# A change to a kernel

A Trainium2 kernel in raw Bass. Each change is traced through the code before it is run; then its result is given, and at the end why.

## The inputs

From the reference program:

~~~python
kernel_name = 'mk_adj_preln_d4_adj_r2_5cfa3b'
~~~

The reference program's inputs, by name, type and shape:

~~~text
x: float32 [8, 1024, 128]
adj: int32 [8, 1024, 1024]
L0_gnn_W: float32 [256, 128]
L0_gnn_b: float32 [128]
L1_gnn_W: float32 [128, 128]
L1_gnn_a: float32 [256, 1]
L2_gnn_W: float32 [128, 128]
L2_gnn_a: float32 [256, 1]
L3_gnn_Wq: float32 [128, 128]
L3_gnn_bq: float32 [128]
L3_gnn_Wk: float32 [128, 128]
L3_gnn_bk: float32 [128]
L3_gnn_Wv: float32 [128, 128]
L3_gnn_bv: float32 [128]
L3_gnn_Wo: float32 [128, 128]
L3_gnn_bo: float32 [128]
~~~

## The kernel

This version passes the check below. Parts that the changes do not touch are left out, as marked.

~~~python
import concourse.bass as bass
from concourse import mybir
from contextlib import ExitStack
F32 = mybir.dt.float32
BF16 = mybir.dt.bfloat16
FP8 = mybir.dt.float8e4
I32 = mybir.dt.int32
U32 = mybir.dt.uint32
ALU = mybir.AluOpType
ACT = mybir.ActivationFunctionType
AX = mybir.AxisListType.X
B, N, C = 8, 1024, 128
P = 128
T = N // P
# ... lines 15 to 38 left out
SLOTS = 5
# ... lines 40 to 45 left out
class Count:
    def __init__(self, sem, per):
        self.sem, self.per = sem, per
    def of(self, g, n):
        return g * self.per + n
    def before(self, g, n):
        return g * self.per + (n - self.per)
def not_first(g):
    return not isinstance(g, int) or g > 0
class Chain:
    def __init__(self, count, g, n=0):
        self.sem, self.count, self.g, self.n = count.sem, count, g, n
# ... lines 58 to 61 left out
def build(nc, x, adj, W0, b0, W1, a1, W2, a2, Wq, bq, Wk, bk, Wv, bv, Wo, bo, out):
    ctx = ExitStack()
    with ctx:
        def sb(name, shape, dt=F32):
            return ctx.enter_context(nc.sbuf_tensor(name, shape, dt))
        def sem(name):
            return ctx.enter_context(nc.semaphore(name))
# ... lines 69 to 71 left out
        identb = sb("identb", [P, P], BF16)
        ones = sb("ones", [P, P])
        onesb = sb("onesb", [P, P], BF16)
        wbase = sb("wbase", [P, NW])
        wbit = sb("wbit", [P, 2, WB], I32)
        identbig = sb("identbig", [P, P], BF16)
        ones3 = sb("ones3", [3, N], BF16)
        zrow = sb("zrow", [1, C])
        w0 = sb("w0", [P, 2, C])
        b0r = sb("b0r", [1, C])
        wadd = [sb("wadd1", [P, C + 2]), sb("wadd2", [P, C + 2])]
        aadd = [sb("aadd1", [P, 2]), sb("aadd2", [P, 2])]
        wsrc = [sb("wsrc1", [P, P]), sb("wsrc2", [P, P])]
        wdst = [sb("wdst1", [P, P]), sb("wdst2", [P, P])]
        wT = sb("wT", [P, 4, C])
# ... lines 87 to 93 stand in the diff
        adjk = sb("adjk", [P, 2, N], I32)
        word = sb("word", [P, 2, NW])
        key = sb("key", [P, 2, NW])
        wtop = sb("wtop", [P, 2, 8 * ROUNDS])
        wint = sb("wint", [P, 2, 2, 8 * ROUNDS], I32)
        bits = sb("bits", [P, 2, 2, 8 * ROUNDS * WB], I32)
        key2 = sb("key2", [P, 2, 8 * ROUNDS * WB])
        vals = sb("vals", [P, 2, 8 * ROUNDS])
        idx = sb("idx", [P, 2, T, S], U32)
        rows = sb("rows", [P, 2, S * C])
        agg = sb("agg", [P, 2, C])
        aggT = sb("aggT", [P, C])
        lnA = sb("lnA", [P, T, 12])
        xB = sb("xB", [P, T, C])
        outT = sb("outT", [P, 2, N])
# ... lines 109 to 148 left out
        rdh = sb("rdh", [P, NG, T // 2, 2 * GH])
        ps = ctx.enter_context(nc.psum_tensor("ps", [P, 8, HALF], F32))
        hscr = [nc.dram_tensor(f"hscr{n}", (N + 1, C), F32).ap() for n in range(2)]
        def banks(b):
            return ps[:, b:b + 2, :].rearrange("p b n -> p (b n)")
        def bankb(b):
            return ps[:, b, :].bitcast(BF16)
        ABANK = 7
        OUTB = 4
        MXB = 5
        CS = 2 * (C + 2)
        s_wload = sem("s_wload")
        s_const = sem("s_const")
        s_setpe = sem("s_setpe")
        s_setdve = sem("s_setdve")
# ... lines 164 to 170 stand in the diff
        h_stored = count("h_stored", 16)
        hTA_full = count("hTA_full", 2)
        abank_act = count("abank_act", 2 + T)
        abank_dve = count("abank_dve", T)
        idx_ready = count("idx_ready", T)
        gathered = [count("gath0", 16 * S * T // 2), count("gath1", 16 * S * T // 2)]
        rows_used = count("rows_used", T)
        aggT_full = count("aggT_full", T)
        l0_full = count("l0_full", T)
        ch_lnA = count("ch_lnA", LN_STEPS)
        list_steps = count("list_steps", T * TK)
        adjm_loaded = [count("adjm0", 16 * T // 2), count("adjm1", 16 * T // 2)]
        mb_made = count("mb_made", T)
        mT_full = count("mT_full", T)
        mT_made = count("mT_made", T)
# ... lines 186 to 243 left out
                both(g + 1, 0, g + 2, g + 3)
            both(B - 3, (B - 3) % 2, B - 2, B - 1)
            both(B - 2, (B - 2) % 2, B - 1, None)
            both(B - 1, (B - 1) % 2, None, None)
        @block.sync
        def _(sp):
            row = lambda v: v.rearrange("(a n) -> a n", a=1)
            col = lambda v: v.rearrange("(n a) -> n a", a=1)
            loads = [
                (w0[:, :, :], W0.rearrange("(t p) n -> p t n", t=2)), (b0r[:, :], row(b0)),
                (wadd[0][:, 0:C], W1), (wadd[1][:, 0:C], W2),
                (aadd[0][:, 0:1], a1[0:P, :]), (aadd[0][:, 1:2], a1[P:2 * P, :]),
                (aadd[1][:, 0:1], a2[0:P, :]), (aadd[1][:, 1:2], a2[P:2 * P, :]),
                (wnat[:, 0, :], Wq), (wnat[:, 1, :], Wk), (wnat[:, 2, :], Wv), (wnat[:, 3, :], Wo),
                (bqk[:, 0:1], col(bq)), (bqk[:, 1:2], col(bk)),
# ... lines 259 to 269 stand in the diff
                elif not_first(g):
                    sp.wait_ge(list_steps.sem, list_steps.before(g, 2 * TK * (PAIRS - 1) + 2 * 3))
                apart(sp)
                for u in range(2):
                    t = 2 * q + u
                    sp.dma_start(adjk[:, u, :], adj[g, t * P:(t + 1) * P, :]).then_inc(adjk_loaded[u].sem, 16)
            def store_h(g, par):
                sp.wait_ge(hA_ready.sem, hA_ready.of(g, 1))
                sp.dma_start(hscr[par][0:N, :].rearrange("(t p) c -> p t c", p=P), hA[:, :, :]).then_inc(h_stored.sem, 16)
            def load_stacks(g):
                sp.wait_ge(pv_full.sem, pv_full.of(g, 2 * len(ADD_TILES)))
                apart(sp)
                for h in range(H):
                    for n, (side, part) in enumerate(PART_ORDER):
                        if h == 0 and n < 4:
                            sp.wait_ge(qk_act.sem, qk_act.of(g, n + 1))
                        elif h == 0:
                            sp.wait_ge(qk_dve.sem, qk_dve.of(g, n - 1))
                        stack = (stackq, stackk)[side]
                        for m, term in enumerate(TERMS):
                            if term[side] == part:
                                sp.dma_start(stack[m * D:(m + 1) * D, h, :],
                                             parts[h * D:(h + 1) * D, side, part, :]).then_inc(stacked[h].sem, 16)
                    sp.dma_start(stackk[KQ:KS, h, :], ones3[:, :]).then_inc(stacked[h].sem, 16)
            def store(g):
# ... lines 295 to 301 stand in the diff
                sp.wait_ge(s_const, 1)
                for b in range(2):
# ... lines 304 to 325 stand in the diff
        @block.gpsimd
        def _(pool):
            pool.memset(ident[:, :], 0.0).then_inc(s_ready, 1)
            pool.memset(zrow[:, :], 0.0).then_inc(s_const, 1)
            pool.iota(wbase[:, :].bitcast(I32), pattern=[[-2 ** WB, NW]], base=2 ** WB * NW, channel_multiplier=0).then_inc(s_ready, 1)
            pool.wait_ge(s_ready, 2)
            pool.affine_select(out=ident[:, :], in_=ident[:, :], compare_op=ALU.not_equal, fill=1.0,
                               base=0, pattern=[[-1, P]], channel_multiplier=1).then_inc(s_ready, 1)
            pool.wait_ge(s_zero, 32)
            def gather(g, par):
                for t in range(T):
                    pool.wait_ge(idx_ready.sem, idx_ready.of(g, t + 1))
                    if t == 0:
                        pool.wait_ge(h_stored.sem, h_stored.of(g, 16))
                    if t >= 2:
                        pool.wait_ge(rows_used.sem, rows_used.of(g, t - 1))
                    elif not_first(g):
                        pool.wait_ge(rows_used.sem, rows_used.before(g, T - 1 + t))
                    apart(pool)
                    for k in range(S):
                        pool.indirect_dma_start(
                            out=rows[:, t % 2, k * C:(k + 1) * C], out_offset=None, in_=hscr[par][:, :],
                            in_offset=bass.IndirectOffsetOnAxis(ap=idx[:, par, t, k:k + 1], axis=0),
                        ).then_inc(gathered[t % 2].sem, 16)
            def both(g, par, a, n):
                if a is not None:
                    gather(a, 1 - par)
            graphs(pool, lambda a, n: gather(a, 0), both)
        @block.vector
        def _(dve):
# ... lines 356 to 392 left out
            def layernorm_rows(ch, src, st):
                mean, var = st[:, :, 6:7], st[:, :, 7:8]
                w, r, q = st[:, :, 8:9], st[:, :, 9:10], st[:, :, 10:11]
                for t in range(T):
                    last = V.bn_stats(st[:, t, 0:6], src[:, t, :])
# ... lines 398 to 403 left out
                dve.wait_ge(ch.sem, ch.next())
                V.tensor_scalar(w, var, EPS, None, ALU.add).then_inc(ch.sem, 1)
                dve.wait_ge(ch.sem, ch.next())
                V.tensor_scalar(r.bitcast(I32), w.bitcast(I32), -0.5, float(0x5f3759df), ALU.mult, ALU.add).then_inc(ch.sem, 1)
                dve.wait_ge(ch.sem, ch.next())
                for _ in range(NEWTON):
                    V.tensor_tensor(q, r, r, ALU.mult).then_inc(ch.sem, 1)
                    dve.wait_ge(ch.sem, ch.next())
                    V.scalar_tensor_tensor(out=q, in0=q, scalar=-0.5, in1=w, op0=ALU.mult, op1=ALU.mult).then_inc(ch.sem, 1)
                    dve.wait_ge(ch.sem, ch.next())
                    V.scalar_tensor_tensor(out=r, in0=q, scalar=1.5, in1=r, op0=ALU.add, op1=ALU.mult).then_inc(ch.sem, 1)
                    dve.wait_ge(ch.sem, ch.next())
            def layernorm(src, dst, st):
                for t in range(T):
# ... lines 418 to 428 stand in the diff
                    dve.wait_ge(hTA_full.sem, hTA_full.before(g, 2))
                ch = Chain(ch_lnA, g)
                layernorm_rows(ch, src, lnA)
                layernorm(src, hA, lnA).then_inc(ch.sem, 1)
                dve.wait_ge(ch.sem, ch.next())
                V.tensor_scalar(hA[:, :, :], hA[:, :, :], 0.0, None, ALU.max).then_inc(hA_ready.sem, 1)
            def eight_by_eight(ch, top, keys):
                for r in range(ROUNDS):
                    for u in range(2):
                        dve.wait_ge(ch.sem, ch.next())
                        apart(dve)
                        V.max(top[:, u, 8 * r:8 * r + 8], keys[:, u, :]).then_inc(ch.sem, 1)
                    if r < ROUNDS - 1:
                        for u in range(2):
# ... lines 443 to 445 left out
            def list_words(g, q):
# ... lines 447 to 464 left out
            def list_top(g, q):
                eight_by_eight(Chain(list_steps, g, 2 * (q * TK + 4)), wtop, key)
            def list_places(g, q, par):
# ... lines 468 to 491 left out
                for u in range(2):
                    dve.wait_ge(ch.sem, ch.next())
                    V.tensor_scalar(idx[:, par, 2 * q + u, :], vals[:, u, 0:S], -1.0, float(N), ALU.mult,
                                    ALU.add).then_inc(idx_ready.sem, 1)
            def lists(g, q, par):
                list_words(g, q)
                list_top(g, q)
                list_places(g, q, par)
            def reduce_rows(g, t):
                dve.wait_ge(gathered[t % 2].sem, gathered[t % 2].of(g, 16 * S * (t // 2 + 1)))
                if t >= 2:
                    dve.wait_ge(aggT_full.sem, aggT_full.of(g, t - 1))
                else:
                    if not_first(g):
# ... lines 506 to 523 stand in the diff
                dve.wait_ge(idx_ready.sem, idx_ready.of(g, T))
                V.tensor_scalar(ecol[:, :], idx[:, par, :, 0], float(N), None, ALU.is_equal).then_inc(ch_mb.sem, 1)
            def empties_row(g):
                if not_first(g):
                    dve.wait_ge(pv_full.sem, pv_full.before(g, 2 * len(ADD_TILES)))
                dve.wait_ge(erow_full.sem, erow_full.of(g, 1))
                V.tensor_copy(erow[:, :], bankb(ABANK)[0:1, :]).then_inc(erow_ready.sem, 1)
            def empties_nan(g):
                if not_first(g):
                    dve.wait_ge(xo_ready.sem, xo_ready.before(g, 1))
                ch = Chain(ch_mb, g)
                dve.wait_ge(ch.sem, ch.next())
                V.tensor_scalar(nancol[:, :], ecol[:, :], HUGE, HUGE, ALU.mult, ALU.mult).then_inc(ch.sem, 1)
                dve.wait_ge(ch.sem, ch.next())
                V.tensor_scalar(nancol[:, :], nancol[:, :], 0.0, None, ALU.mult).then_inc(ch.sem, 1)
                dve.wait_ge(ch.sem, ch.next())
            def norm_rows_B(g, l):
                if l == 0:
                    dve.wait_ge(abank_dve.sem, abank_dve.of(g, T))
                else:
                    dve.wait_ge(x_ready.sem, x_ready.of(g, l))
                layernorm_rows(Chain(ch_lnB, g, l * LN_STEPS), xA if l == 0 else xB, lnB)
            def norm_B(g, l):
                if l > 0:
                    dve.wait_ge(hT_full.sem, hT_full.of(g, l))
                elif not_first(g):
                    dve.wait_ge(out_evac.sem, out_evac.before(g, NG))
                    dve.wait_ge(otr_full.sem, otr_full.before(g, 2))
                ch = Chain(ch_lnB, g, (l + 1) * LN_STEPS - 1)
                layernorm(xA if l == 0 else xB, xn, lnB).then_inc(ch.sem, 1)
# ... lines 554 to 601 left out
            def add_out(g, l):
# ... lines 603 to 612 left out
                if l == 0:
# ... lines 614 to 624 left out
                    V.scalar_tensor_tensor(out=xB[:, :, :], in0=y.rearrange("p (t c) -> p t c", t=T), scalar=-1.0,
                                           in1=xB[:, :, :], op0=ALU.add, op1=ALU.add).then_inc(x_ready.sem, 1)
                else:
                    for t0, t1, pv in pvs:
                        for t in range(t0, t1):
                            last = V.scalar_tensor_tensor(out=xB[:, t, :], in0=pv[:, t - t0, 0:C],
                                                          scalar=rden[:, t:t + 1], in1=xB[:, t, :],
                                                          op0=ALU.mult, op1=ALU.add)
                    last.then_inc(x_ready.sem, 1)
            def qkv(g):
                for n in range(2):
                    dve.wait_ge(qk_act.sem, qk_act.of(g, n + 1))
                    V.scalar_tensor_tensor(out=qkr[:, n, :], in0=banks(2 - 2 * n), scalar=bqk[:, n:n + 1],
                                           in1=parts[:, n, 0, :], op0=ALU.add, op1=ALU.subtract).then_inc(qk_dve.sem, 1)
                dve.wait_ge(v_full.sem, v_full.of(g, 1))
                for n in range(2):
                    last = V.tensor_tensor(vaug[:, 4 * n:4 * n + 4, :, 0:D],
                                           ps[:, MXB + n, :].rearrange("p (t h d) -> p t h d", t=4, h=H),
                                           bvb[:, :].rearrange("p (a h d) -> p a h d", a=1, h=H).broadcast_to([P, 4, H, D]), ALU.add)
                last.then_inc(v_ready.sem, 1)
# ... lines 645 to 651 stand in the diff
                            v = hh * T + t
                            dve.wait_ge(mx_full.sem, mx_full.of(g, v + 1))
                            apart(dve)
                            V.tensor_tensor_reduce(
                                out=junk[:, v % 2, :], in0=banks(2 * (v % 2)), in1=mb[:, t, :], scale=1.0,
                                scalar=-HUGE, op0=ALU.add, op1=ALU.max, accum_out=mxp[:, 0, hh, t:t + 1]).then_inc(mx_used.sem, 1)
                        else:
                            for n in range(2):
                                u = MX0 + (((grp - 1) * GH + hh) * T + t) * 2 + n
                                dve.wait_ge(mx_full.sem, mx_full.of(g, u + 1))
                                apart(dve)
                                V.tensor_tensor_reduce(
# ... lines 664 to 670 stand in the diff
                V.tensor_tensor(neg, mxp[:, 0, :, :], mxp[:, 1 if grp else 0, :, :], ALU.max).then_inc(ch.sem, 1)
                dve.wait_ge(ch.sem, ch.next())
                V.tensor_scalar(m3[:, :, :, 0], neg, -1.0, None, ALU.mult).then_inc(ch.sem, 1)
                dve.wait_ge(ch.sem, ch.next())
                V.scalar_tensor_tensor(out=r, in0=neg, scalar=-1.0, in1=m3[:, :, :, 0], op0=ALU.mult, op1=ALU.subtract).then_inc(ch.sem, 1)
                dve.wait_ge(ch.sem, ch.next())
                V.tensor_copy(m3[:, :, :, 1], r).then_inc(ch.sem, 1)
                dve.wait_ge(ch.sem, ch.next())
                V.tensor_tensor(m3[:, :, :, 2], r, m3[:, :, :, 1], ALU.subtract).then_inc(m_ready.sem, 1)
            def normalise(g):
                ch = Chain(ch_o, g)
                by_tile = att.rearrange("p (i t h d) -> p i t h d", i=2, t=T // 2, h=H)
                for half in range(2):
                    dve.wait_ge(otr_full.sem, otr_full.of(g, half + 1))
                    den = banks(2 * half).rearrange("p (a d) -> p a d", d=D * 2)[:, :, D]
                    V.reciprocal(rdh[:, 2 * half:2 * half + 2, :, :].rearrange("p g t q -> p (g t q)"), den).then_inc(ch.sem, 1)
                    dve.wait_ge(ch.sem, ch.next())
                    for grp in range(2 * half, 2 * half + 2):
                        o = ps[:, grp, :].rearrange("p (t h i d) -> p t h i d", t=T // 2, h=GH, i=2)
                        rd = rdh[:, grp, :, :].rearrange("p t (h i a) -> p t h i a", h=GH, a=1)
                        for ih in range(2):
                            last = V.tensor_tensor(by_tile[:, ih, :, grp * GH:(grp + 1) * GH, :], o[:, :, :, ih, 0:D],
                                                   rd[:, :, :, ih, :].broadcast_to([P, T // 2, GH, D]), ALU.mult)
                    last.then_inc(att_ready.sem, 1)
            def last_residual(g):
                dve.wait_ge(y3_full.sem, y3_full.of(g, 1))
                for t in range(T):
                    last = V.scalar_tensor_tensor(out=xo[:, t, :], in0=banks(0)[:, t * C:(t + 1) * C],
                                                  scalar=nancol[:, t:t + 1], in1=xB[:, t, :], op0=ALU.add, op1=ALU.add)
                last.then_inc(xo_ready.sem, 1)
            def stages(g, par, a, n):
                def beside(what, *args):
                    if a is not None:
                        what(a, *args)
                def ahead(what, *args):
# ... lines 706 to 721 stand in the diff
                add_max(g, 1)
# ... lines 723 to 767 stand in the diff
                empties_nan(a)
            graphs(dve, first, stages)
        @block.scalar
        def _(act):
            A = act
            def evac_hA(g):
                for n in range(2):
                    act.wait_ge(hTA_full.sem, hTA_full.of(g, n + 1))
                    if n == 0:
                        if not_first(g):
                            act.wait_ge(l0_full.sem, l0_full.before(g, T))
                    A.activation(hTA[:, n * HALF:(n + 1) * HALF], ps[:, ABANK, :], ACT.Copy).then_inc(abank_act.sem, 1)
            def evac_agg(g, t):
                act.wait_ge(aggT_full.sem, aggT_full.of(g, t + 1))
                if t >= 1:
                    act.wait_ge(l0_full.sem, l0_full.of(g, t))
                A.activation(aggT[:, :], ps[:, ABANK, 0:P], ACT.Copy).then_inc(abank_act.sem, 1)
            def mask(g, t):
                if t == 0 and not_first(g):
                    act.wait_ge(mx_used.sem, mx_used.before(g, MXN))
                act.wait_ge(adjm_loaded[t % 2].sem, adjm_loaded[t % 2].of(g, 16 * (t // 2 + 1)))
                if t == 0 and not_first(g):
                    act.wait_ge(mT_full.sem, mT_full.before(g, T))
                A.activation(mb[:, t, :], adjm[:, t % 2, :], ACT.Copy, bias=-BIG, scale=BIG).then_inc(mb_made.sem, 1)
            def load_mask(g, t):
                if t >= 2:
                    act.wait_ge(mb_made.sem, mb_made.of(g, t - 1))
                elif not_first(g):
                    act.wait_ge(mb_made.sem, mb_made.before(g, T - 1 + t))
                apart(act)
                act.dma_start(adjm[:, t % 2, :], adj[g, t * P:(t + 1) * P, :]).then_inc(adjm_loaded[t % 2].sem, 16)
            def mask_T(g, jt):
                act.wait_ge(mT_full.sem, mT_full.of(g, jt + 1))
                apart(act)
                A.activation(mT[:, jt, :], bankb(jt % 2), ACT.Copy, scale=1.0 / BIG,
                             saturate=False).then_inc(mT_made.sem, 1)
            def take_x(g):
# ... lines 805 to 812 stand in the diff
                A.activation(hT[:, :], banks(0), ACT.Relu).then_inc(hT_ready.sem, 1)
            def add_evac(g, l):
                act.wait_ge(proj_full.sem, proj_full.of(g, l + 1))
                for n, (t0, t1) in enumerate(ADD_TILES):
                    m = t1 - t0
                    last = A.activation(haug[:, t0:t1, 0:C + 2], ps[:, 2 + n, 0:m * (C + 2)].rearrange(
                        "p (t c) -> p t c", t=m), ACT.Copy)
                last.then_inc(proj_act.sem, 1)
                act.wait_ge(ns_full.sem, ns_full.of(g, l + 1))
                if l == 0:
                    if not_first(g):
                        act.wait_ge(o_stored.sem, o_stored.before(g, 16))
                A.activation(NS, banks(0), ACT.Copy).then_inc(ns_ready.sem, 1)
                act.wait_ge(cs_full.sem, cs_full.of(g, l + 1))
                A.activation(colsum[:, :], ps[0:1, OUTB, CS:CS + AW], ACT.Copy).then_inc(cs_ready.sem, 1)
            def add_exp(g, l):
                for jt in range(T):
                    n = l * T + jt
                    act.wait_ge(z_ready.sem, z_ready.of(g, n + 1))
                    kw = dict(bias=dcs[:, 1, jt:jt + 1]) if l else {}
                    A.activation(PT[:, jt, :], Z[:, jt % 2, :], ACT.Exp, **kw).then_inc(pt_ready.sem, 1)
# ... lines 834 to 844 left out
            def max_rows(g, grp):
                act.wait_ge(m3_full.sem, m3_full.of(g, grp + 1))
                for hh in range(GH):
                    A.activation(stackq[KQ:KS, grp * GH + hh, :], bankb(MXB)[32 * hh:32 * hh + 3, :],
# ... lines 849 to 852 left out
            def exps(g, grp, beside_half):
                for k in range(T):
                    n = grp * T + k
                    for m in range(GH):
                        act.wait_ge(st_full.sem, st_full.of(g, 2 * n + m + 1))
                        if n >= 2 and m == 0:
                            act.wait_ge(pv3_done.sem, pv3_done.of(g, n - 1))
                        A.activation(PT3[:, n % 2, 2 * m:2 * m + 2, :], ps[:, 2 * m:2 * m + 2, :],
                                     ACT.Exp).then_inc(p_ready.sem, 1)
                        if k == 0 and m == 0 and grp > 0:
                            out_copy(g, grp - 1)
                        beside_half(2 * k + m)
            def att_evac(g):
                act.wait_ge(attT_full.sem, attT_full.of(g, 1))
                A.activation(attT, banks(MXB), ACT.Copy).then_inc(attT_ready.sem, 1)
            def stages(g, par, a, n):
                def beside(what, *args):
                    if a is not None:
                        what(a, *args)
                take_x(g)
                relu_T(g, 0)
# ... lines 874 to 882 stand in the diff
                add_evac(g, 1)
                beside(evac_agg, 2)
                add_exp(g, 1)
                beside(evac_agg, 3)
                relu_T(g, 2)
                qk_evac(g)
# ... lines 889 to 900 stand in the diff
                def masks(half):
                    k = half // 2
                    if half % 2:
                        beside(mask, k)
                    elif 1 <= k < T - 1:
                        beside(load_mask, k + 1)
                exps(g, 3, masks)
                out_copy(g, 3)
                att_evac(g)
            def first(a, n):
                load_mask(a, 0)
                load_mask(a, 1)
                evac_hA(a)
                for t in range(T):
# ... lines 915 to 917 left out
                for t in range(T):
                    evac_agg(a, t)
            graphs(act, first, stages)
        @block.tensor
        def _(pe):
# ... lines 923 to 935 left out
            def trans_hA(g):
                pe.wait_ge(hA_ready.sem, hA_ready.of(g, 1))
                for n in range(2):
                    if n == 0:
                        if not_first(g):
                            pe.wait_ge(erow_ready.sem, erow_ready.before(g, 1))
                    else:
                        pe.wait_ge(abank_act.sem, abank_act.of(g, 1))
                    for t in range(4 * n, 4 * n + 4):
                        last = pe.transpose(ps[:, ABANK, (t % 4) * P:(t % 4 + 1) * P], hA[:, t, :], ident[:, :])
                    last.then_inc(hTA_full.sem, 1)
            def agg_T(g, t):
# ... lines 948 to 950 left out
                else:
                    pe.wait_ge(abank_dve.sem, abank_dve.of(g, t))
                pe.transpose(ps[:, ABANK, 0:P], agg[:, t % 2, :], ident[:, :]).then_inc(aggT_full.sem, 1)
            def agg_out(g, t):
                pe.wait_ge(abank_act.sem, abank_act.of(g, 3 + t))
                o = ps[:, ABANK, P:2 * P]
# ... lines 957 to 959 left out
            def agg_tile(g, t):
                agg_T(g, t)
                agg_out(g, t)
            def erow_T(g):
                pe.wait_ge(ch_mb.sem, ch_mb.of(g, 1))
                pe.wait_ge(abank_dve.sem, abank_dve.of(g, T))
                for t in range(T):
                    last = pe.transpose(bankb(ABANK)[0:1, t * P:(t + 1) * P], ecol[:, t:t + 1], identb[:, :])
# ... lines 968 to 978 left out
            def trans_x(g, l):
                pe.wait_ge(ch_lnB.sem, ch_lnB.of(g, (l + 1) * LN_STEPS))
                if l == 0:
                    if not_first(g):
                        pe.wait_ge(xo_ready.sem, xo_ready.before(g, 1))
# ... lines 984 to 993 left out
                    pe.wait_ge(x_ready.sem, x_ready.of(g, 1))
                for n in range(2):
                    last = M(ps[:, MXB + n, :], wdst[l][:, :], hT[:, n * HALF:(n + 1) * HALF], start=True, stop=True)
                last.then_inc(d_full.sem, 1)
                for n, (t0, t1) in enumerate(ADD_TILES):
                    for t in range(t0, t1):
                        o = ps[:, 2 + n, (t - t0) * (C + 2):(t - t0 + 1) * (C + 2)]
                        last = M(o, hT[:, t * P:(t + 1) * P], wadd[l][:, :], start=True, stop=True)
                last.then_inc(proj_full.sem, 1)
                for n in range(2):
                    last = M(ps[:, n, :], wsrc[l][:, :], hT[:, n * HALF:(n + 1) * HALF], start=True, stop=True)
                last.then_inc(ns_full.sem, 1)
            def add_colsum(g, l):
                pe.wait_ge(proj_act.sem, proj_act.of(g, l + 1))
# ... lines 1008 to 1018 stand in the diff
                    pe.wait_ge(mT_made.sem, mT_made.of(g, T))
                for jt in range(T):
                    if jt >= 2:
                        pe.wait_ge(z_ready.sem, z_ready.of(g, l * T + jt - 1))
                    for n in range(2):
                        o = ps[:, 2 * (jt % 2) + n, :]
                        M(o, onesb[0:3, :], c3row[:, n * HALF:(n + 1) * HALF], start=True, stop=False)
                        last = M(o, identbig[:, :], mT[:, jt, n * HALF:(n + 1) * HALF], start=False, stop=True)
                    last.then_inc(bias_full.sem, 1)
            def add_pv(g, l):
                pe.wait_ge(z_ready.sem, z_ready.of(g, (l + 1) * T))
                pe.wait_ge(pt_ready.sem, pt_ready.of(g, (l + 1) * T))
                pe.wait_ge(cs_ready.sem, cs_ready.of(g, l + 1))
                for n, (t0, t1) in enumerate(ADD_TILES):
# ... lines 1033 to 1075 left out
            def max_rows(g, grp):
# ... lines 1077 to 1079 left out
                for hh in range(GH):
                    for t in range(T):
                        last = pe.transpose(bankb(MXB)[32 * hh:32 * hh + 3, t * P:(t + 1) * P], m3[:, hh, t, 0:3],
                                            identb[:, :])
                last.then_inc(m3_full.sem, 1)
            def attend(g, grp, beside_slot):
                def scores(k, m, slot):
# ... lines 1087 to 1091 left out
                    for ih in range(2):
# ... lines 1093 to 1098 left out
                        beside_slot(slot + ih)
# ... lines 1100 to 1108 left out
                for k in range(T):
                    scores(k, 0, SLOTS * k)
                    if k > 0:
                        sums(k - 1)
                    beside_slot(SLOTS * k + 2)
                    scores(k, 1, SLOTS * k + 3)
# ... lines 1115 to 1117 left out
            def project(g):
                for half in range(2):
                    pe.wait_ge(out_evac.sem, out_evac.of(g, 2 * half + 2))
                    if half == 0:
                        pe.wait_ge(p_ready.sem, p_ready.of(g, NG * T * 2))
                    for grp in range(2 * half, 2 * half + 2):
# ... lines 1124 to 1126 left out
                    if half == 1:
# ... lines 1128 to 1133 left out
                for t in range(T):
                    last = pe.transpose(ps[:, MXB + t // 4, (t % 4) * P:(t % 4 + 1) * P], att[:, t * P:(t + 1) * P],
                                        ident[:, :])
                last.then_inc(attT_full.sem, 1)
                pe.wait_ge(attT_ready.sem, attT_ready.of(g, 1))
                for t in range(T):
                    o = ps[:, t // 4, (t % 4) * P:(t % 4 + 1) * P]
                    last = M(o, attT[:, t * P:(t + 1) * P], wT[:, 3, :], start=False, stop=(t % 4 == 3))
                last.then_inc(y3_full.sem, 1)
            def stages(g, par, a, n):
                def beside(what, *args):
                    if a is not None:
                        what(a, *args)
                trans_x(g, 0)
                add_proj(g, 0)
# ... lines 1149 to 1163 stand in the diff
                trans_x(g, 2)
                qkv(g)
                beside(agg_tile, 4)
# ... lines 1167 to 1180 stand in the diff
                project(g)
            def first(a, n):
                trans_hA(a)
                for t in range(T):
                    agg_tile(a, t)
                erow_T(a)
            graphs(pe, first, stages)
_INS = ['x', 'adj', 'L0_gnn_W', 'L0_gnn_b', 'L1_gnn_W', 'L1_gnn_a', 'L2_gnn_W', 'L2_gnn_a', 'L3_gnn_Wq', 'L3_gnn_bq',
        'L3_gnn_Wk', 'L3_gnn_bk', 'L3_gnn_Wv', 'L3_gnn_bv', 'L3_gnn_Wo', 'L3_gnn_bo']
def kernel(**inputs):
    import numpy as np
    import concourse.bacc as bacc
    from concourse.bass_utils import run_bass_kernel_spmd
    nc = bacc.Bacc("TRN2", target_bir_lowering=False, num_devices=1)
    arrays, args = {}, []
    for name in _INS:
        a = np.ascontiguousarray(inputs[name])
        arrays[f"in_{name}"] = a
        args.append(nc.dram_tensor(f"in_{name}", a.shape, mybir.dt.from_np(a.dtype), kind="ExternalInput").ap())
    args.append(nc.dram_tensor("out_x", (B, N, C), F32, kind="ExternalOutput").ap())
    build(nc, *args)
    return run_bass_kernel_spmd(nc, [arrays], core_ids=[0]).results[0]["out_x"]
~~~

## The check

Each version is built for the chip and then run in the instruction-level simulator with its race detector on. The run must end, and the outputs must be finite and agree with the reference within bounds. A version can fail by a data race, a semaphore race, a deadlock, NaN or inf, wrong values, a read of memory that it has not written, or a refusal by the build. The simulator fills memory that was never written with NaN and refuses most reads of bytes that still belong to an earlier tile.

## Change 1, to the kernel above

~~~diff
--- before.py
+++ after.py
@@ -87,7 +87,7 @@
         bqk = sb("bqk", [P, 2])
         bvb = sb("bvb", [P, C])
         bor = sb("bor", [1, C])
-        x0 = sb("x0", [P, T, C])
+        x0 = sb("x0", [P, 2, T, C])
         xA = sb("xA", [P, T, C])
         hA = sb("hA", [P, T, C])
         hTA = sb("hTA", [P, N])
@@ -164,7 +164,6 @@
         s_setact = sem("s_setact")
         s_zero = sem("s_zero")
         s_ready = sem("s_ready")
-        s_early = sem("s_early")
         x_loaded = count("x_loaded", 16)
         adjk_loaded = [count("adjk0", 16 * T // 2), count("adjk1", 16 * T // 2)]
         hA_ready = count("hA_ready", 1)
@@ -259,11 +258,11 @@
                 (bvb[:, :], row(bv).broadcast_to([P, C])), (bor[:, :], row(bo)),
             ]
             assert len(loads) == LOADS
-            def load_x(g):
-                if not_first(g):
-                    sp.wait_ge(abank_dve.sem, abank_dve.before(g, T))
+            def load_x(g, par, done):
+                if done is not None:
+                    sp.wait_ge(abank_dve.sem, abank_dve.of(done, T))
                 apart(sp)
-                sp.dma_start(x0[:, :, :], x[g, :, :].rearrange("(t p) c -> p t c", p=P)).then_inc(x_loaded.sem, 16)
+                sp.dma_start(x0[:, par, :, :], x[g, :, :].rearrange("(t p) c -> p t c", p=P)).then_inc(x_loaded.sem, 16)
             def load_adj(g, q):
                 if q > 0:
                     sp.wait_ge(list_steps.sem, list_steps.of(g, 2 * TK * (q - 1) + 2 * 3))
@@ -295,7 +294,7 @@
                 sp.wait_ge(xo_ready.sem, xo_ready.of(g, 1))
                 sp.dma_start(out[g, :, :].rearrange("(t p) c -> p t c", p=P), xo).then_inc(o_stored.sem, 16)
             def first(a, n):
-                load_x(a)
+                load_x(a, 0, None)
                 load_adj(a, 0)
                 for dst, src in loads:
                     sp.dma_start(dst, src).then_inc(s_wload, 16)
@@ -304,22 +303,21 @@
                     sp.dma_start(hscr[b][N:N + 1, :], zrow[:, :]).then_inc(s_zero, 16)
                 store_h(a, 0)
                 load_adj(a, 1)
-                sp.dma_start(xB[:, :, :], x[n, :, :].rearrange("(t p) c -> p t c", p=P)).then_inc(s_early, 16)
+                load_x(n, 1, None)
                 for q in range(2, PAIRS):
                     load_adj(a, q)
                 store_h(n, 1)
                 for q in range(PAIRS):
                     load_adj(n, q)
-                load_x(n)
             def both(g, par, a, n):
                 if n is not None:
+                    load_x(n, par, g)
                     for q in range(PAIRS - 1):
                         load_adj(n, q)
                 load_stacks(g)
                 if n is not None:
+                    store_h(n, par)
                     load_adj(n, PAIRS - 1)
-                    load_x(n)
-                    store_h(n, par)
                 store(g)
             graphs(sp, first, both)
             sp.wait_ge(o_stored.sem, 16 * B)
@@ -418,11 +416,9 @@
                     last = V.tensor_scalar(dst[:, t, :], src[:, t, :], st[:, t, 6:7], st[:, t, 9:10],
                                            ALU.subtract, ALU.mult)
                 return last
-            def norm_A(g, src):
-                if src is xB:
-                    dve.wait_ge(s_early, 16)
-                else:
-                    dve.wait_ge(x_loaded.sem, x_loaded.of(g, 16))
+            def norm_A(g, par):
+                src = x0[:, par, :, :]
+                dve.wait_ge(x_loaded.sem, x_loaded.of(g, 16))
                 if not_first(g):
                     dve.wait_ge(h_stored.sem, h_stored.before(g, 16))
                 if not_first(g):
@@ -506,18 +502,16 @@
                         dve.wait_ge(aggT_full.sem, aggT_full.before(g, T - 1 + t))
                 V.tensor_reduce(out=agg[:, t % 2, :], in_=rows[:, t % 2, :].rearrange("p (k c) -> p c k", k=S),
                                 axis=AX, op=ALU.max).then_inc(rows_used.sem, 1)
-            def finish_rows(g, t):
+            def finish_rows(g, t, par):
                 dve.wait_ge(l0_full.sem, l0_full.of(g, t + 1))
-                if t == 0:
-                    dve.wait_ge(x_loaded.sem, x_loaded.of(g, 16))
                 if t == 0 and not_first(g):
                     dve.wait_ge(x_taken.sem, x_taken.before(g, 1))
-                V.scalar_tensor_tensor(out=xA[:, t, :], in0=ps[:, ABANK, P:2 * P], scalar=0.0, in1=x0[:, t, :],
+                V.scalar_tensor_tensor(out=xA[:, t, :], in0=ps[:, ABANK, P:2 * P], scalar=0.0, in1=x0[:, par, t, :],
                                        op0=ALU.max, op1=ALU.add).then_inc(abank_dve.sem, 1)
-            def reduce_step(g, t):
+            def reduce_step(g, t, par):
                 reduce_rows(g, t)
                 if t >= 1:
-                    finish_rows(g, t - 1)
+                    finish_rows(g, t - 1, par)
             def mark_empties(g, par):
                 if not_first(g):
                     dve.wait_ge(erow_full.sem, erow_full.before(g, 1))
@@ -645,7 +639,7 @@
                 for n in range(2):
                     dve.wait_ge(qk_act.sem, qk_act.of(g, 3 + n))
                     V.tensor_tensor(parts[:, n, 2, :], qkr[:, n, :], parts[:, n, 1, :], ALU.subtract).then_inc(qk_dve.sem, 1)
-            def head_max(g, grp, after_head):
+            def head_max(g, grp):
                 for hh in range(GH):
                     for t in range(T):
                         if grp == 0:
@@ -664,7 +658,6 @@
                                     out=junk[:, 0, n * HALF:(n + 1) * HALF], in0=ps[:, MXB + n, :],
                                     in1=mb[:, t, n * HALF:(n + 1) * HALF], scale=1.0, scalar=-HUGE, op0=ALU.add,
                                     op1=ALU.max, accum_out=mxp[:, n, hh, t:t + 1]).then_inc(mx_used.sem, 1)
-                    after_head(hh)
                 ch = Chain(ch_m, g, 4 * grp)
                 neg, r = mneg[:, 0, :, :], mneg[:, 1, :, :]
                 dve.wait_ge(mx_used.sem, mx_used.of(g, MX0 + grp * GH * T * 2))
@@ -706,16 +699,21 @@
                     if n is not None:
                         what(n, *args)
                 norm_B(g, 0)
-                beside(reduce_rows, 0)
+                if not_first(g):
+                    beside(reduce_rows, 0)
+                    beside(reduce_rows, 1)
                 add_max(g, 0)
-                beside(reduce_rows, 1)
+                if not not_first(g):
+                    beside(reduce_rows, 0)
                 add_row(g, 0)
                 add_logits(g, 0)
+                if not not_first(g):
+                    beside(reduce_rows, 1)
                 ahead(lists, 0, par)
-                beside(finish_rows, 0)
+                beside(finish_rows, 0, 1 - par)
                 beside(reduce_rows, 2)
                 add_out(g, 0)
-                beside(finish_rows, 1)
+                beside(finish_rows, 1, 1 - par)
                 norm_rows_B(g, 1)
                 norm_B(g, 1)
                 beside(reduce_rows, 3)
@@ -723,45 +721,43 @@
                 add_row(g, 1)
                 add_logits(g, 1)
                 ahead(lists, 1, par)
-                beside(finish_rows, 2)
+                beside(finish_rows, 2, 1 - par)
                 beside(reduce_rows, 4)
                 add_out(g, 1)
-                beside(finish_rows, 3)
+                beside(finish_rows, 3, 1 - par)
                 norm_rows_B(g, 2)
                 norm_B(g, 2)
                 beside(reduce_rows, 5)
                 qkv(g)
-                beside(finish_rows, 4)
-                beside(reduce_rows, 6)
-                beside(finish_rows, 5)
-                head_max(g, 0, lambda hh: None)
-                ahead(list_words, 2)
-                ahead(list_top, 2)
-                head_max(g, 1, lambda hh: None)
-                ahead(list_places, 2, par)
-                head_max(g, 2, lambda hh: beside(reduce_step, 7) if hh == 0 else None)
-                beside(finish_rows, 7)
+                beside(finish_rows, 4, 1 - par)
+                head_max(g, 0)
+                beside(reduce_step, 6, 1 - par)
+                head_max(g, 1)
+                beside(reduce_step, 7, 1 - par)
+                head_max(g, 2)
+                beside(finish_rows, 7, 1 - par)
                 beside(mark_empties, 1 - par)
-                head_max(g, 3, lambda hh: None)
-                ahead(norm_A, x0)
+                ahead(norm_A, par)
+                head_max(g, 3)
                 beside(empties_row)
+                ahead(lists, 2, par)
                 ahead(lists, 3, par)
                 normalise(g)
                 beside(norm_rows_B, 0)
                 last_residual(g)
                 beside(empties_nan)
             def first(a, n):
-                norm_A(a, x0)
+                norm_A(a, 0)
                 lists(a, 0, 0)
                 prepare_weights()
                 for q in range(1, PAIRS):
                     lists(a, q, 0)
-                norm_A(n, xB)
-                for t in range(T):
-                    reduce_step(a, t)
+                norm_A(n, 1)
+                for t in range(T):
+                    reduce_step(a, t, 0)
                     if t % 2 == 0:
                         lists(n, t // 2, 1)
-                finish_rows(a, T - 1)
+                finish_rows(a, T - 1, 0)
                 mark_empties(a, 0)
                 norm_rows_B(a, 0)
                 empties_row(a)
@@ -805,8 +801,6 @@
                 act.wait_ge(abank_dve.sem, abank_dve.of(g, T))
                 if not_first(g):
                     act.wait_ge(xo_ready.sem, xo_ready.before(g, 1))
-                else:
-                    act.wait_ge(hA_ready.sem, hA_ready.of(1, 1))
                 A.activation(xB[:, :, :], xA[:, :, :], ACT.Copy).then_inc(x_taken.sem, 1)
             def relu_T(g, l):
                 act.wait_ge(hT_full.sem, hT_full.of(g, l + 1))
@@ -874,9 +868,12 @@
                 add_evac(g, 0)
                 for t in range(T):
                     mask_T(g, t)
+                beside(evac_hA)
+                if not_first(g):
+                    beside(evac_agg, 0)
                 add_exp(g, 0)
-                beside(evac_hA)
-                beside(evac_agg, 0)
+                if not not_first(g):
+                    beside(evac_agg, 0)
                 add_elu(g)
                 beside(evac_agg, 1)
                 relu_T(g, 1)
@@ -889,12 +886,11 @@
                 beside(evac_agg, 4)
                 beside(evac_agg, 5)
                 max_rows(g, 0)
-                beside(evac_agg, 6)
                 beside(load_mask, 0)
                 beside(load_mask, 1)
-                exps(g, 0, lambda half: None)
+                exps(g, 0, lambda half: beside(evac_agg, 6) if half == 3 else None)
                 max_rows(g, 1)
-                exps(g, 1, lambda half: beside(evac_agg, 7) if half == 11 else None)
+                exps(g, 1, lambda half: beside(evac_agg, 7) if half == 3 else None)
                 max_rows(g, 2)
                 exps(g, 2, lambda half: None)
                 max_rows(g, 3)
@@ -1008,11 +1004,12 @@
                 for jt in range(T):
                     last = M(ps[0:1, OUTB, CS:CS + AW], ones[:, 0:1], haug[:, jt, :], start=(jt == 0), stop=(jt == T - 1))
                 last.then_inc(cs_full.sem, 1)
-            def add_bias(g, l):
+            def c_rows(g, l):
                 pe.wait_ge(c_ready.sem, c_ready.of(g, l + 1))
                 for t in range(T):
                     last = pe.transpose(bankb(MXB)[0:3, t * P:(t + 1) * P], c3[:, t, 0:3], identb[:, :])
                 last.then_inc(c3_full.sem, 1)
+            def add_bias(g, l):
                 pe.wait_ge(c3row_ready.sem, c3row_ready.of(g, l + 1))
                 pe.wait_ge(ns_ready.sem, ns_ready.of(g, l + 1))
                 if l == 0:
@@ -1149,15 +1146,20 @@
                 add_colsum(g, 0)
                 for t in range(T):
                     mask_T(g, t)
+                c_rows(g, 0)
+                beside(trans_hA)
+                if not_first(g):
+                    beside(agg_tile, 0)
                 add_bias(g, 0)
-                beside(trans_hA)
-                beside(agg_tile, 0)
+                if not not_first(g):
+                    beside(agg_tile, 0)
                 add_pv(g, 0)
                 beside(agg_tile, 1)
                 trans_x(g, 1)
                 add_proj(g, 1)
                 add_colsum(g, 1)
                 beside(agg_tile, 2)
+                c_rows(g, 1)
                 add_bias(g, 1)
                 add_pv(g, 1)
                 beside(agg_tile, 3)
@@ -1167,14 +1169,13 @@
                 beside(agg_tile, 5)
                 first_scores(g)
                 max_rows(g, 0)
-                beside(agg_tile, 6)
                 def maxima(grp, slot):
                     if slot < GH * T * 2:
                         next_scores(g, grp + 1, slot)
-                    if grp == 1 and slot == SLOTS * 5 + 4:
-                        beside(agg_T, 7)
-                    if grp == 1 and slot == SLOTS * 6 + 4:
-                        beside(agg_out, 7)
+                    if grp < 2 and slot == 4:
+                        beside(agg_T, 6 + grp)
+                    if grp < 2 and slot == 12:
+                        beside(agg_out, 6 + grp)
                 for grp in range(NG - 1):
                     attend(g, grp, lambda slot: maxima(grp, slot))
                 attend(g, NG - 1, lambda slot: beside(erow_T) if slot == 2 * SLOTS else None)
~~~

### Trace

1. The hunks in order.
 - `x0` becomes `[P, 2, T, C]`.
 - `s_early` is removed.
 - `load_x(g, par, done)` writes `x0[:, par]` and waits on `abank_dve.of(done, T)`.
 - SP `first` loads graph 1 into half 1 instead of `xB`. SP `both` puts `load_x` first and `store_h` before the last `load_adj`.
 - For its load, `norm_A(g, par)` waits on `x_loaded` only. `finish_rows` takes `par` and loses its `x_loaded` wait.
 - `head_max` loses its callback.
 - The DVE order in `stages` changes.
 - `take_x` loses its `hA_ready.of(1, 1)` wait.
 - ACT `evac_hA` and `evac_agg` 0, 6 and 7 move.
 - `c_rows` is split from `add_bias`. PE `trans_hA` and aggregation tiles 0, 6 and 7 move.

2. Space and names. `x0` grows by T·C·4 = 8·128·4 = 4096 bytes per partition. The total cannot be formed, because declarations in lines 109 to 148 are left out. The old staging in `xB` may hint at tight space, but that proves nothing. Both printed uses of `s_early` are gone. `x0[:, par, :, :]` gives a [P, T, C] view, and `src[:, t, :]` indexes it correctly.

3. Which half belongs to which graph? The calls `both(g + 1, 0, g + 2, g + 3)` and `both(B - 3, (B - 3) % 2, ...)` give par = g % 2, a = g+1, n = g+2. Graph n therefore shares half par with g, and a has 1-par. `first` uses 0 for graph 0 and 1 for graph 1. Stage 0 finishes graph 1 with 1-0 = 1; stage 1 finishes graph 2 with 0, where `load_x(2, 0, 0)` put it. In stage 5, a = 6 reads half 0 and n = 7 loads half 1. The indices agree.

4. Can `load_x(n, par, g)` overwrite live data? The last reader of graph g's half is `finish_rows(g, 7, ...)`, whose increment brings `abank_dve` to 8g+8. `norm_A(g)` read it earlier on the strict-FIFO DVE and chained its steps through waits. `abank_dve.of(g, T)` covers both.

5. Can two loads in flight share `x_loaded`? The Trainium skill's DMA page warns that increments of 16 from two flying DMAs mix.
 - Graph 0 ends at 16. Load 1 follows `store_h(0)`, which waits for `hA_ready`, made after DVE waited for 16.
 - Load 2 needs `abank_dve` = 8, and DVE reaches that after `norm_A(1, 1)` waited for 32.
 - Load 3 comes after `store_h(2)` on SP, which needs `norm_A(2)` past its wait for 48.
 
 Never two at once. The wait removed from `finish_rows` was already met by DVE in `norm_A` of the same graph.

6. Does `take_x(0)` miss an order without the removed wait? `xB` no longer receives x[1], so no DMA write or LayerNorm read stands before ACT's copy. `xA` is complete through `abank_dve.of(0, 8)`.

7. SP progress. `load_x(n)` waits for finished work of g, done by the previous stage. `load_adj(n, 0..2)` needs list steps up to pair 1, which DVE performs before `qkv`. `load_stacks(g)` waits only on stage g's own producers. `store_h(n)` waits on `norm_A(n)`, now after `head_max(g, 2)`; the stacks those heads need are already issued. `load_adj(n, 3)` needs pair 2's steps, and pair 2's data was issued before the stacks. `lists(n, 3)` receives its data before `store(g)`. No cycle.

8. `hA` and `hscr`. `norm_A(n)` waits for `h_stored` of a and `hTA_full` of a, both from work already behind it. `store_h(n, par)` writes `hscr[par]`, last read by gather(g). DVE waited for those gathers before `finish_rows(g, 7)`, so `hA_ready` of n orders the overwrite. Gather(a) reads the other scratch.

9. Start of stage g > 0. DVE runs `reduce_rows(a, 0)` and `(a, 1)`. Gathers 0 and 1 need only `rows_used` of g, plus indices and rows already made; `aggT_full.before` values 7 and 8 are met. After `add_max`, PE does `c_rows(g, 0)`, then `trans_hA(a)`. Its first half waits for `erow_ready` of g, given in stage g-1; its second for `abank_act.of(a, 1)`, and ACT reaches `evac_hA` after `mask_T`. `agg_tile(a, 0)` waits for count 3, given by `evac_agg(a, 0)` ahead of `add_exp`. Then `add_bias` runs and supplies `add_logits`. The `c_rows` split keeps bank 5's order; bank 7 carries the new work. The interiors of `add_max` and `add_row` are omitted.

10. Stage 0. PE order is c_rows, trans_hA(1), add_bias, agg_tile(1, 0). DVE does `reduce_rows(1, 0)` between max and row, and `reduce_rows(1, 1)` after the logits. ACT runs add_exp before evac_agg. Does PE's wait for `abank_act` block logits? Bias matmuls for all jt precede agg_tile, so `z_ready` can finish, ACT leaves `add_exp`, and count 3 arrives. It closes.

11. Tile 6. DVE does head_max(0), reduce_rows(6), finish_rows(5), head_max(1). Reduction 6 needs `aggT_full` 5; finish 5 needs `l0_full` 6, from agg_tile(5) before `first_scores`. With SLOTS = 5, slots are 0, 1, 2, 3, 4 for k = 0 and 10, 11, 12 for k = 2, so slots 4 and 12 both occur. At slot 4, `agg_T(6)` follows scores whose `mx_used` waits need head_max(1); DVE reaches that without slot 4. At slot 12, `agg_out(6)` needs `abank_act` 9. ACT gives it at half 3 (k=1, m=1), after `st_full` 4, supplied by PE's k=1 scores at slots 8 and 9. PE is past them, and `evac_agg(6)` needs the slot-4 transpose and `l0_full` 6, from agg_tile(5).

12. Tile 7. After head_max(1), reduce_rows(7) needs `aggT_full` 6 (slot 4) and finish_rows(6) needs `l0_full` 7 (slot 12), both in group 0. Group 1 slot 4 transposes 7 and slot 12 multiplies; evac 7 sits at half 3 again. head_max(2) follows and finish_rows(7) gets `l0_full` 8. On bank 7 the transposes of tiles 6 and 7 each await the prior finish and their matmuls the ACT copy, so no two engines meet there in these tiles.

13. End of stage. `erow_T` in group 3 at slot 10 waits for `ch_mb` and `abank_dve` 8, both ahead of head_max(3) on DVE. `empties_row` follows head_max(3). Lists 2 and 3 come next, with indices into half par whose readers, gather(g) and `mark_empties(g)`, are done. Counts stay in graph and pair order. With a or n None the helpers skip.

14. Forecast. No ordering fault emerges. The riskiest new access is the DMA into `x0[:, par]` at the start of `both`, closed by `sp.wait_ge(abank_dve.sem, abank_dve.of(done, T))`. What remains uncertain is the 4 KiB growth against an unseen total, and the omitted helper bodies. A pass is expected.

Verdict before the run: it passes the check (chance of passing: 83 in 100).

### Result

The version passed the check.

## Why change 1 passed

A near version deadlocked:

~~~text
DeadlockException: Deadlock detected!
simulate(): machine quiescent with 48 timeline(s) still parked — deadlock:
  core 0 I-118: parked on SemWait { wait: SyncWait { sync_type: semaphore, id: 122, ant_name: Some("list_steps"), wait_mode: sem_ge_imm, wait_value: Some(406), wait_reg: None }, receive_overhead_ns: 0 }
  core 0 I-15030: parked on SemWait { wait: SyncWait { sync_type: semaphore, id: 119, ant_name: Some("aggT_full"), wait_mode: sem_ge_imm, wait_value: Some(9), wait_reg: None }, receive_overhead_ns: 8 }
[cut]
~~~

From that version to this one:

~~~diff
--- before.py
+++ after.py
@@ -870,6 +870,9 @@
                     mask_T(g, t)
                 beside(evac_hA)
-                beside(evac_agg, 0)
+                if not_first(g):
+                    beside(evac_agg, 0)
                 add_exp(g, 0)
+                if not not_first(g):
+                    beside(evac_agg, 0)
                 add_elu(g)
                 beside(evac_agg, 1)
~~~

The riskiest place is where graph a's tile 0 crosses `add_exp(g, 0)`, because PE and ACT must cross it on the same side in each stage. In stage 0, PE runs `add_bias(g, 0)` and then, under `if not not_first(g)`, `agg_tile` 0, while DVE reduces tile 0 only after `add_max`. ACT's matching `if not not_first(g)` puts `evac_agg` 0 after `add_exp`. In later stages all three do tile 0 earlier.

The near version called `beside(evac_agg, 0)` before `add_exp` in every stage. Its message shows a wait for `aggT_full` 9, which is `aggT_full.of(1, 1)`: graph 1's first transpose, 8 + 1. ACT therefore sits before `add_exp(0, 0)`, and no `pt_ready` comes. PE's transpose stands behind `add_bias`, which for jt >= 2 waits on `z_ready`. DVE likely stops in `add_logits`, since `Z` has two slots (`jt % 2`); that body is left out. The wait for `list_steps` 406 fits SP's `load_adj(2, 1)`: 16·TK + 6 with TK = 25. It depends on `lists(2, 0)`, which DVE reaches only after `add_logits`, so it is a consequence.

The rule comes from the code and the message: each engine runs its queue in program order, so a wait must not stand ahead of work on which its own increment depends.

On a chip. No chip run of this version is shown, and a pass in the simulator leaves that open.

The trace in hindsight. Step 10 decided it: it tested stage 0 apart, with PE's transpose behind `add_bias` and ACT's `add_exp` ahead of `evac_agg`. It asked about PE's wait for `abank_act`, though, and did not name the opposite order on ACT, the one that deadlocked. Step 12 has one false detail. It credits `aggT_full` 6, which `reduce_rows(7)` needs, to slot 4 of group 0. Count 6 is tile 5's transpose, made by `agg_tile` 5 before `first_scores`, while the slot-4 transpose of tile 6 gives count 7. The need is met earlier than the step says, so its conclusion stands. Steps 9 and 10 rest on left-out bodies of `add_max`, `add_row` and `add_logits`, steps 11 and 12 on those of the score helpers. Step 2 left the space total open. The result settles, for this checker, the 4096-byte growth and the omitted bodies.

To carry over. When work for the next graph is moved across a producer and consumer loop with few slots, check on every engine, and separately for the first stage, that no wait stands ahead of that loop while the increment it needs stands behind it.
